# A change to a kernel

A Trainium2 kernel in raw Bass. Each change is traced through the code before it is run; then its result is given, and at the end why.

## The inputs

The reference program's inputs, by name, type and shape:

~~~text
x: float32 [16, 128, 256]
ctx_2048: float32 [16, 128, 512]
g_xattn: float32 [1]
g_ffn: float32 [1]
L0_xattn_Wq: float32 [256, 1024]
L0_xattn_Wkv: float32 [512, 2048]
L0_xattn_null_kv: float32 [2, 64]
L0_xattn_Wout: float32 [1024, 256]
L0_xattn_ln_scale: float32 [256]
L0_xattn_ln_bias: float32 [256]
L0_ffn_w_gate: float32 [768, 256]
L0_ffn_w_up: float32 [768, 256]
L0_ffn_w_down: float32 [256, 768]
~~~

## The kernel

This version passes the check below. Parts that the changes do not touch are left out, as marked.

~~~python
from contextlib import ExitStack
import concourse.bass as bass
from concourse import mybir
ALU = mybir.AluOpType
ACT = mybir.ActivationFunctionType
AX = mybir.AxisListType
F32 = mybir.dt.float32
F32R = mybir.dt.float32r
I16 = mybir.dt.int16
U16 = mybir.dt.uint16
I32 = mybir.dt.int32
P = 128
EPS_LN = 1e-5
EPS_OUT = 1e-6
QMAX = 32767.0
WMAX = 7.0
WBLOCK = 32
MIN_SCALE = 1e-12
RSQRT_MAGIC = 1597463007.0
NEWTON = 3
TERMS = ((0, 0), (0, 1), (1, 0))
def wait(engine, sem, value):
    if not isinstance(value, int) or value > 0:
        engine.wait_ge(sem, value)
class Chain:
    def __init__(self, engine, sem, per):
        self.engine, self.sem, self.per = engine, sem, per
    def start(self, call, done=0):
        self.base, self.k = call * self.per, done
    def count(self, ins):
        self.k += 1
        ins.then_inc(self.sem, 1)
    def wait(self):
        self.engine.wait_ge(self.sem, self.base + self.k)
    def link(self, ins):
        self.count(ins)
        self.wait()
    def end(self):
        assert self.k == self.per, (self.k, self.per)
def gated_cross_attention_ffn(nc, x, ctx, g_xattn, g_ffn, Wq, Wkv, null_kv, Wout, ln_scale, ln_bias,
                              w_gate, w_up, w_down, out):
    B, S, D = x.shape
    C = ctx.shape[1] * ctx.shape[2]
    INNER = Wq.shape[1]
    DH = null_kv.shape[1]
    HEADS = INNER // DH
    I = w_gate.shape[0]
    GB = 2
    NG = B // GB
    TG = GB * S
    KD, KC, KF = D // P, C // P, INNER // P
    NS = KF
    KI = I // P
    NT = B * S // P
    QW = S + 2
    NK = S + 1
    NBK = I * D // P // WBLOCK
    SCALE = float(DH) ** -0.5
    PRO = (["X", "q0", "q2", "q4", "q6", "k0", "k2", "k4", "k6"] +
           ["V00", "V10", "V01", "V11", "X", "W"])
    PRO_BEFORE = {2: 1, 4: 1, 5: 1, 6: 2, 7: 1, 8: 1, 9: 1}
    PLAN = ([["Q0"], ["Q1"], ["Q2"], ["Q3"], ["Q4"], ["Q5", "V00"], ["Q6", "V10"], ["Q7", "X"]],
            ["V01", "V11", "C", "W"])
    PLAN_PENULT = ([["Q0"], ["Q1"], ["Q2"], ["Q3"], ["Q4"], ["V00"], ["Q5"], ["Q6"]], ["V10", "W"])
    PLAN_FINAL = ([["V01"], ["V11"], ["Q7", "F0"], ["F1"], ["F2"], ["F3"], ["F4"], ["F5", "F6"]],
                  ["F7", "F8", "W"])
    BODY, PENULT, FINAL = ([u for step in steps + [tail] for u in step if u != "C"]
                           for steps, tail in (PLAN, PLAN_PENULT, PLAN_FINAL))
    LOOPED = NG - 2
    def units(g):
        if isinstance(g, str):
            return PRO, 0
        if isinstance(g, int) and g == NG - 1:
            return FINAL, len(PRO) + LOOPED * len(BODY) + len(PENULT)
        return (PENULT if isinstance(g, int) and g == LOOPED else BODY), g * len(BODY) + len(PRO)
    def plan(g):
        if isinstance(g, int) and g >= LOOPED:
            return (PLAN_PENULT, PLAN_FINAL)[g - LOOPED]
        return PLAN
    def is_split(kind):
        return kind[0] in "XF"
    def by_scalar(kind, peeled):
        return kind[0] not in "VW" or (kind == "W" and peeled)
    def by_vector_unit(kind):
        return kind[0] in "XFV"
    def before(g, of_pro, of_body, of_penult):
        if isinstance(g, str):
            return 0
        if isinstance(g, int) and g > LOOPED:
            return of_pro + LOOPED * of_body + of_penult
        return g * of_body + of_pro
    def copied(g, pos):
        pro = isinstance(g, str)
        done = sum(by_scalar(k, pro) for k in units(g)[0][:pos + 1])
        return before(g, sum(by_scalar(k, True) for k in PRO), sum(by_scalar(k, False) for k in BODY),
                      sum(by_scalar(k, False) for k in PENULT)) + done
    def low_made(g, pos):
        return before(g, *(sum(map(by_vector_unit, of)) for of in (PRO, BODY, PENULT))) + sum(
            map(by_vector_unit, units(g)[0][:pos + 1]))
    def parity(g, pos):
        if isinstance(g, str) or isinstance(g, int):
            return (units(g)[1] + pos) % 2
        return (len(PRO) + pos) % 2
    def feeds(g):
        return not isinstance(g, int) or g < LOOPED
    x_t = x.rearrange("b s d -> s b d")
    out_t = out.rearrange("b s d -> s b d")
    x2_dram = nc.dram_tensor("x2_scratch", (B, S, D), F32, kind="Internal").ap()
    x2_t = x2_dram.rearrange("b s d -> s b d")
    keep, att, ffn = ExitStack(), ExitStack(), ExitStack()
    with keep:
        stack = [keep]
        def sb(name, shape, dt=F32):
            return stack[0].enter_context(nc.sbuf_tensor(name, shape, dt))
        def sem(name):
            return keep.enter_context(nc.semaphore(name))
        ident = sb("ident", [P, P])
        gates = sb("gates", [P, 2])
        mean_var = sb("mean_var", [P, NT, 2])
        x2_max = sb("x2_max", [P, NT])
        x2_min = sb("x2_min", [P, NT])
        pause = sb("pause", [P, 1])
        spare = sb("spare", [P, 1])
        small = sb("small", [P, 32])
        stack[0] = att
        wv = [sb(f"wv{i}", [P, KC, INNER], F32R) for i in range(2)]
        craw = sb("craw", [P, KC, TG])
        wk = [sb(f"wk{i}", [P, KC, INNER], F32R) for i in range(2)]
        wq = [sb(f"wq{i}", [P, KD, INNER], F32R) for i in range(2)]
        wout = [sb(f"wout{i}", [P, KF, D], F32R) for i in range(2)]
        fraw = sb("fraw", [P, 3, NBK, WBLOCK])
        fint = sb("fint", [P, NBK, WBLOCK], I16)
        fs = sb("fs", [P, 2, NBK])
        qk = sb("qk", [P, NS, 2 * GB, QW])
        v = sb("v", [P, GB, NS, P])
        xnT = [sb(f"xnT{i}", [P, KD, TG], F32R) for i in range(2)]
        ctxT = [sb(f"ctxT{i}", [P, KC, TG], F32R) for i in range(2)]
        wc = sb("wc", [P, D], F32R)
        mean = sb("mean", [P, P], F32R)
        nvb = sb("nvb", [P, DH])
        gs = sb("gs", [P, D])
        gb = sb("gb", [P, D])
        nmax = sb("nmax", [P, 2, 4])
        rowsum = sb("rowsum", [P, 2, 4])
        rinv = sb("rinv", [P, 2, 4])
        bn = sb("bn", [P, 4, 6])
        mv = sb("mv", [P, 4, 2])
        rs = sb("rs", [P, 8, 2])
        xa = sb("xa", [P, GB, D])
        xr = sb("xr", [P, GB, D])
        y = sb("y", [P, GB, D])
        late = ExitStack()
        stack[0] = late
        probs = sb("probs", [P, 2, 4, QW])
        pT = sb("pT", [P, 2, 4, P])
        oT = [sb(f"oT{i}", [P, KF, TG], F32R) for i in range(2)]
        late.close()
        stack[0] = late = ExitStack()
        NST = 7
        STW = 1024
        stage = sb("stage", [P, NST, STW])
        nkw = sb("nkw", [P, NS * GB, 2])
        nvr = [sb(f"nvr{i}", [P, P], F32R) for i in range(2)]
        ncol = sb("ncol", [P, 2])
        late.close()
        att.close()
        CH = 1024
        NCH = KI * B * S // CH
        HC = CH // 2
        GS = 6
        stack[0] = ffn
        early = ExitStack()
        stack[0] = early
        wg = [sb(f"wg{i}", [P, KD, I], F32R) for i in range(2)]
        wu = [sb(f"wu{i}", [P, KD, I], F32R) for i in range(2)]
        early.close()
        stack[0] = ffn
        oI = [sb("oI0", [P, 2, KI, 512], F32R)]
        wd = [sb(f"wd{i}", [P, KI, D], F32R) for i in range(2)]
        early = ExitStack()
        stack[0] = early
        x2all = sb("x2all", [P, NT, D])
        early.close()
        stack[0] = ffn
        up = sb("up", [P, KI, B * S])
        early = ExitStack()
        stack[0] = early
        oI.append(sb("oI1", [P, 2, KI, 512], F32R))
        early.close()
        early = ExitStack()
        stack[0] = early
        oI1_place = sb("oI1_place", [P, 2, KI, 512])
        xlast = sb("xlast", [P, 2, 2, D])
        early.close()
        stack[0] = ffn
        xT = [sb(f"xT{i}", [P, KD, B * S], F32R) for i in range(2)]
        gate = sb("gate", [P, KI, B * S])
        tgi = sb("tgi", [P, GS, HC], I16)
        tsi = sb("tsi", [P, GS, HC], U16)
        tui = sb("tui", [P, 4, CH], I16)
        early = ExitStack()
        stack[0] = early
        tsg = sb("tsg", [P, 4, HC])
        early.close()
        stack[0] = ffn
        tpi = sb("tpi", [P, 4, CH], I16)
        xi = sb("xi", [P, 2, 2, D], I16)
        early = ExitStack()
        stack[0] = early
        xf = sb("xf", [P, 2, 2, D])
        early.close()
        stack[0] = ffn
        yout = sb("yout", [P, 2, 2, D])
        xres = sb("xres", [P, 2, 2, D])
        fa = sb("fa", [P, 4, NT])
        rs3 = sb("rs3", [P, 4, NT])
        amax = sb("amax", [P, 4, 2 * 4 * KI])
        row = sb("row", [P, P])
        ffn.close()
        bank = [keep.enter_context(nc.psum_tensor(f"bank{i}", [P, 512], F32)) for i in range(8)]
        score_bank = [[bank[0], bank[1]], [bank[2], bank[3]]]
        pt_bank, pv_bank = bank[4], bank[5]
        unit_bank = [bank[6], bank[7]]
        stage_in = [sem(f"stage_in{i}") for i in range(NST)]
        wsplit_hi, wsplit_lo = sem("wsplit_hi"), sem("wsplit_lo")
        const_in, const_ready, null_ready = sem("const_in"), sem("const_ready"), sem("null_ready")
        ident_ready, ident_zero, tanh_done = sem("ident_ready"), sem("ident_zero"), sem("tanh_done")
        ctx_hi, ctx_lo = sem("ctx_hi"), sem("ctx_lo")
        x_in, ctx_in, xres_in, x2_out = sem("x_in"), sem("ctx_in"), sem("xres_in"), sem("x2_out")
        xn_ready = sem("xn_ready")
        unit_done, unit_hi, unit_lo, w_free = sem("unit_done"), sem("unit_hi"), sem("unit_lo"), sem("w_free")
        scores_done, max_done, exp_done = sem("scores_done"), sem("max_done"), sem("exp_done")
        rinv_done, norm_done = sem("rinv_done"), sem("norm_done")
        pt_done, pt_copied = sem("pt_done"), sem("pt_copied")
        pv_done, ot_hi, ot_lo = sem("pv_done"), sem("ot_hi"), sem("ot_lo")
        ln1_chain, ln2_chain, ln3_chain = sem("ln1_chain"), sem("ln2_chain"), sem("ln3_chain")
        prep_chain, fchain = sem("prep_chain"), sem("fchain")
        xgb_ready, x2_ready, x2_stats = sem("xgb_ready"), sem("x2_ready"), sem("x2_stats")
        fraw_in = [sem(f"fraw_in{i}") for i in range(3)]
        fint_ready, fw_ready = sem("fint_ready"), sem("fw_ready")
        gm_t, gm_1, scale_ready = sem("gm_t"), sem("gm_1"), sem("scale_ready")
        x2all_in, xaffine, xi_first, xi_ready = sem("x2all_in"), sem("xaffine"), sem("xi_first"), sem("xi_ready")
        xf_ready, xt_done, xt_hi, xt_lo = sem("xf_ready"), sem("xt_done"), sem("xt_hi"), sem("xt_lo")
        gu_done, gu_out, gu_max = sem("gu_done"), sem("gu_out"), sem("gu_max")
        gi_ready, sg_ready, si_ready, p_ready = sem("gi_ready"), sem("sg_ready"), sem("si_ready"), sem("p_ready")
        pi_scalar, pi_pool, ui_ready = sem("pi_scalar"), sem("pi_pool"), sem("ui_ready")
        o_made, o_max, oi_ready = sem("o_made"), sem("o_max"), sem("oi_ready")
        oh_ready, ol_ready = sem("oh_ready"), sem("ol_ready")
        down_done, fin_scaled, y_ready, y_last = sem("down_done"), sem("fin_scaled"), sem("y_ready"), sem("y_last")
        xres_ld = [sem(f"xres_ld{i}") for i in range(2)]
        y_out = [sem(f"y_out{i}") for i in range(2)]
        y_out_last, xlast_in = sem("y_out_last"), sem("xlast_in")
        block = keep.enter_context(nc.Block())
        wq_r = Wq.rearrange("(k p) f -> p k f", p=P)
        wkv_r = Wkv.rearrange("(k p) f -> p k f", p=P)
        wout_r = Wout.rearrange("(k p) f -> p k f", p=P)
        pieces = [([w[:, k, :] for w in wq], wq_r[:, k, :], SCALE, None) for k in range(KD)]
        pieces += [([w[:, k, :] for w in wk], wkv_r[:, k, 0:INNER], 1.0, None) for k in range(KC)]
        pieces += [([w[:, k, :] for w in wv], wkv_r[:, k, INNER:], 1.0, None) for k in range(KC)]
        pieces += [([w[:, 4 * j:4 * j + 4, :] for w in wout], wout_r[:, 4 * j:4 * j + 4, :], 1.0, 4) for j in range(2)]
        NPC = len(pieces)
        READY_Q, READY_K, READY_V = KD, KD + KC, KD + 2 * KC
        def stage_view(i, fold):
            s = stage[:, i % NST, :]
            return s if fold is None else s.rearrange("p (a b) -> p a b", a=fold)
        fw_r = [w.rearrange("(j p) h -> p j h", p=P) for w in (w_gate, w_up, w_down)]
        def unit_view(kind, hl):
            if kind[0] == "Q":
                return qk[:, int(kind[1]), :, 0:S]
            if kind[0] in "qk":
                c, a = int(kind[1]), GB * "qk".index(kind[0])
                return qk[:, c:c + 2, a:a + GB, 0:S]
            if kind[0] == "V":
                b, h = int(kind[1]), int(kind[2])
                return v[:, b, 4 * h:4 * h + 4, :].rearrange("p c d -> p (c d)")
            if kind == "X":
                return xnT[hl][:, :, :]
            i = int(kind[1])
            m, r = i // 3, i % 3
            if m < 2:
                return (wg, wu)[m][hl][:, :, 2 * r * P:(2 * r + 2) * P]
            return wd[hl][:, 2 * r:2 * r + 2, :]
        def unit_psum(kind, bk):
            if kind[0] == "Q":
                return bk[:, :].rearrange("p (a s) -> p a s", s=S)
            if kind[0] in "qk":
                return bk[:, :].rearrange("p (c a s) -> p c a s", c=2, s=S)
            if kind[0] == "V":
                return bk[:, :]
            return bk[:, :].rearrange("p (a s) -> p a s", s=2 * P)
        def gate_piece(n):
            return gate[:, n % KI, n // KI * HC:(n // KI + 1) * HC]
        def by_vector(q):
            return q % 6 == 5
        def pool_made(q):
            return sum(not by_vector(i) for i in range(q + 1))
        def rounded_by_scalar(q):
            return q % 3 != 0
        def up_chunk(q):
            return up[:, :, :].rearrange("p j t -> p (j t)")[:, q * CH:(q + 1) * CH]
        def rounded(engine, q):
            engine.wait_ge(ui_ready, q + 1)
            if rounded_by_scalar(q):
                engine.wait_ge(pi_scalar, sum(rounded_by_scalar(i) for i in range(q + 1)))
            else:
                engine.wait_ge(pi_pool, q // 3 + 1)
        def up_piece(n):
            return up[:, n % KI, n // KI * HC:(n // KI + 1) * HC]
        def oint(n):
            return tui[:, 2 + n % 4 // 2, n % 2 * HC:(n % 2 + 1) * HC]
        @block.sync
        def _(sp):
            sp.dma_start(xa[:, :, :], x_t[:, 0:GB, :]).then_inc(x_in, 16)
            for i, (_, src, _, fold) in enumerate(pieces):
                if i >= NST:
                    sp.wait_ge(wsplit_lo, i - NST + 1)
                sp.dma_start(stage_view(i, fold), src).then_inc(stage_in[i % NST], 16)
                if i == READY_Q - 1:
                    sp.dma_start(craw[:, :, :], ctx[0, :, :, :]).then_inc(ctx_in, 16)
                if i == 6:
                    sp.wait_ge(unit_done, 1)
                    sp.dma_start(xa[:, :, :], x_t[:, GB:2 * GB, :]).then_inc(x_in, 16)
                if i == 7:
                    sp.wait_ge(ctx_lo, 1)
                    sp.dma_start(craw[:, :, :], ctx[1, :, :, :]).then_inc(ctx_in, 16)
            for m in range(3):
                sp.dma_start(fraw[:, m, :, :].rearrange("p n w -> p (n w)").rearrange(
                    "p (j h) -> p j h", j=(KI, KI, 2)[m]), fw_r[m]).then_inc(fraw_in[m], 16)
            def group_dma(g):
                if feeds(g):
                    sp.wait_ge(unit_done, g * len(BODY) + len(PRO) - 1)
                    sp.dma_start(xa[:, :, :], x_t[:, bass.ds((g + 2) * GB, GB), :]).then_inc(x_in, 16)
                    sp.wait_ge(ctx_lo, g + 2)
                    sp.dma_start(craw[:, :, :], ctx[bass.ds(g + 2, 1), :, :, :].rearrange(
                        "o p k t -> p (o k) t")).then_inc(ctx_in, 16)
                if not (isinstance(g, int) and g == 0):
                    sp.wait_ge(x2_ready, g)
                    sp.dma_start(x2_t[:, bass.ds((g - 1) * GB, GB), :], y[:, :, :]).then_inc(x2_out, 16)
                sp.dma_start(xr[:, :, :], x_t[:, bass.ds(g * GB, GB), :]).then_inc(xres_in, 16)
            group_dma(0)
            with sp.Fori(1, LOOPED) as g:
                group_dma(g)
            group_dma(NG - 2)
            group_dma(NG - 1)
            sp.wait_ge(unit_done, units(NG - 1)[1] + FINAL.index("Q7") + 1)
            sp.wait_ge(x2_out, 16 * (NG - 1))
            sp.dma_start(x2all[:, 0:(NG - 1) * GB, :], x2_t[:, 0:(NG - 1) * GB, :]).then_inc(x2all_in, 16)
            sp.wait_ge(x2_ready, NG)
            sp.dma_start(x2_t[:, (NG - 1) * GB:, :], x2all[:, (NG - 1) * GB:, :]).then_inc(x2_out, 16)
            sp.wait_ge(x2_out, 16 * NG)
            sp.wait_ge(xi_ready, NT // 2 - 1)
            def load_residual(t):
                sp.dma_start(xres[:, t % 2, :, :], x2_t[:, 2 * t:2 * t + 2, :]).then_inc(xres_ld[t % 2], 16)
            load_residual(0)
            load_residual(1)
            sp.wait_ge(gu_out, 8 * KI)
            sp.dma_start(xlast[:, :, :, :].rearrange("p t b d -> p (t b) d"),
                         x2_t[:, NT - 4:, :]).then_inc(xlast_in, 16)
            for t in range(NT // 2):
                o = out_t[:, 2 * t:2 * t + 2, :]
                if t < 6:
                    sp.wait_ge(y_ready, t + 1)
                    sp.dma_start(o, yout[:, t % 2, :, :]).then_inc(y_out[t % 2], 16)
                else:
                    sp.wait_ge(y_last, t - 5)
                    sp.dma_start(o, xlast[:, t % 2, :, :]).then_inc(y_out_last, 16)
                if t + 2 < NT // 2 - 2:
# ... lines 368 to 372 left out
        def _(pe):
            mm = nc.tensor.matmul
            def unit_read(g, pos):
                if by_vector_unit(units(g)[0][pos]):
                    pe.wait_ge(unit_lo, low_made(g, pos))
                else:
                    pe.wait_ge(unit_hi, copied(g, pos))
            def unit(g, pos):
# ... lines 381 to 452 left out
                else:
                    pe.wait_ge(w_free, g + 1)
                    for b in range(GB):
                        o = bk[:, b * D:(b + 1) * D]
                        mm(o, mean[:, :], wc[:, :], start=True, stop=False)
                        if b == 0:
                            wait(pe, ot_lo, g * NS + NS)
                        for k in range(KF):
                            for i, (a, w) in enumerate(TERMS):
# ... lines 462 to 464 left out
            def scores(g, c):
                if isinstance(g, int) and g == NG - 1 and f"Q{c}" in FINAL:
                    unit_read(g, FINAL.index(f"Q{c}"))
                wait(pe, exp_done, g * NS + c - 1)
                for b in range(GB):
                    for h in range(2):
                        rows = slice(h * DH, (h + 1) * DH)
                        last = mm(score_bank[c % 2][h][:, b * QW:b * QW + QW], qk[rows, c, b, 0:S],
                                  qk[rows, c, GB + b, 0:QW], start=True, stop=True)
                last.then_inc(scores_done, 1)
            def prob_transposes(g, c):
                pe.wait_ge(norm_done, g * NS + c + 1)
                wait(pe, pt_copied, g * NS + c)
                for u in range(4):
                    last = nc.tensor.transpose(pt_bank[:, u * P:(u + 1) * P], probs[:, c % 2, u, 0:S], ident[:, :])
                last.then_inc(pt_done, 1)
            def values(g, c):
                wait(pe, pt_copied, g * NS + c + 1)
                wait(pe, ot_lo, g * NS + c)
                for b in range(GB):
                    for h in range(2):
                        rows = slice(h * DH, (h + 1) * DH)
                        last = mm(pv_bank[rows, b * S:(b + 1) * S], v[:, b, c, rows],
                                  pT[:, c % 2, 2 * h + b, :], start=True, stop=True)
                last.then_inc(pv_done, 1)
            for pos in range(len(PRO)):
# ... lines 491 to 518 left out
            def global_max(n):
                pe.wait_ge(gm_t, n + 1)
                nc.tensor.transpose(bank[0][:, 0:P], small[:, 0:1].to_broadcast([P, P]), ident[:, :]).then_inc(gm_1, 1)
            def x_transposes(t):
                pe.wait_ge(xf_ready, t + 1)
                if t >= 2:
                    pe.wait_ge(xt_lo, t - 1)
                for k in range(KD):
                    for b in range(2):
                        last = nc.tensor.transpose(unit_bank[t % 2][:, (2 * k + b) * P:(2 * k + b + 1) * P],
                                                   xf[:, t % 2, b, k * P:(k + 1) * P], ident[:, :])
                last.then_inc(xt_done, 1)
# ... lines 531 to 569 left out
        def _(act):
            act_copy = ACT.Copy
            def high(dst, src, scale=1.0):
                return nc.scalar.activation(dst, src, act_copy, scale=scale)
            def split(g, pos):
                seq, first = units(g)
                kind = seq[pos]
                if not by_scalar(kind, isinstance(g, str)):
                    return
                act.wait_ge(unit_done, first + pos + 1)
                if kind == "W":
                    high(wc[:, :], unit_bank[parity(g, pos)][:, 0:D]).then_inc(unit_hi, 1)
                else:
                    high(unit_view(kind, 0), unit_psum(kind, unit_bank[parity(g, pos)])).then_inc(unit_hi, 1)
            def exps(g, c):
                act.wait_ge(max_done, g * NS + c + 1)
                wait(act, pt_done, g * NS + c - 1)
                for u in range(4):
                    h, b = u // 2, u % 2
                    last = nc.scalar.activation(probs[:, c % 2, u, 0:NK],
                                                score_bank[c % 2][h][:, b * QW:b * QW + NK], ACT.Exp,
                                                bias=nmax[:, c % 2, u:u + 1], accum_out=rowsum[:, c % 2, u:u + 1])
                last.then_inc(exp_done, 1)
            def out_high(g, c):
                wait(act, pv_done, g * NS + c + 1)
                high(oT[0][:, c, :], pv_bank[:, 0:TG]).then_inc(ot_hi, 1)
            def ctx_high(n, units_before):
                act.wait_ge(ctx_in, (n + 1) * 16)
                wait(act, unit_done, units_before)
                high(ctxT[0][:, :, :], craw[:, :, :]).then_inc(ctx_hi, 1)
            npos = [0]
# ... lines 601 to 646 left out
            def x_float(t):
                act.wait_ge(xi_ready if t else xi_first, max(t, 1))
                if t >= 2:
                    act.wait_ge(xt_done, t - 1)
                high(xf[:, t % 2, :, :], xi[:, t % 2, :, :]).then_inc(xf_ready, 1)
            def x_high(t):
                act.wait_ge(xt_done, t + 1)
                high(xT[0][:, :, t * TG:(t + 1) * TG],
                     unit_bank[t % 2][:, :].rearrange("p (k s) -> p k s", k=KD)).then_inc(xt_hi, 1)
            def gu(m, n):
                tg, j = n // KI, n % KI
                q = m * 4 * KI + n
                act.wait_ge(gu_done, q + 1)
                nc.scalar.activation((gate, up)[m][:, j, tg * 512:(tg + 1) * 512], bank[2 + q % 4][:, :],
                                     act_copy).then_inc(gu_out, 1)
# ... lines 662 to 681 left out
            def sigmoid(q):
                n = HC if q < 4 * KI else 1
                act.wait_ge(gi_ready, q + 1)
                if q >= 4 and by_vector(q - 4):
                    act.wait_ge(p_ready, q - 3)
                elif q >= 4:
                    act.wait_ge(si_ready, pool_made(q - 4))
                nc.scalar.activation(tsg[:, q % 4, 0:n], tgi[:, q % GS, 0:n], ACT.Sigmoid,
                                     scale=small[:, 10:11]).then_inc(sg_ready, 1)
            for q in range(4):
                gu(1, q)
# ... lines 693 to 696 left out
            def up_integers(q):
                if q >= 4:
                    act.wait_ge(o_made, q - 3)
                nc.scalar.activation(tui[:, q % 4, :], up_chunk(q), act_copy, scale=small[:, 12:13]).then_inc(ui_ready, 1)
            act.wait_ge(scale_ready, 2)
            for q in range(4):
                up_integers(q)
            act.wait_ge(scale_ready, 3)
            for q in range(NCH):
                if rounded_by_scalar(q):
                    if q >= 4:
                        act.wait_ge(o_made, q - 3)
                    nc.scalar.activation(tpi[:, q % 4, :], gate_c[:, q * CH:(q + 1) * CH], act_copy,
                                         scale=small[:, 16:17]).then_inc(pi_scalar, 1)
                if q >= 4:
                    up_integers(q)
            def finish(t):
                act.wait_ge(down_done, 2 * t + 2)
                if t >= 2:
                    act.wait_ge(y_out[t % 2], 16 * (t // 2))
                for b in range(2):
                    last = high(yout[:, t % 2, b, :], bank[(2 * t + b) % 8][:, 0:D], small[:, 20:21])
                last.then_inc(fin_scaled, 1)
            act.wait_ge(scale_ready, 5)
            for n in range(4 * KI):
                act.wait_ge(oi_ready, n + 1)
                tg, j = n // KI, n % KI
                if tg >= 2 and j == 0:
# ... lines 725 to 731 left out
        def _(dve):
            V = nc.vector
            def low(dst, src, hi, f=1.0):
                if f == 1.0:
                    return V.tensor_tensor(dst, src, hi.bitcast(F32), ALU.subtract)
                return V.scalar_tensor_tensor(out=dst, in0=src, scalar=f, in1=hi.bitcast(F32), op0=ALU.mult,
                                              op1=ALU.subtract)
            def rsqrt_start(link, var, r, eps):
                link(V.tensor_scalar(r[1], var, eps, None, ALU.add))
                link(V.tensor_scalar(r[0].bitcast(I32), r[1].bitcast(I32), -0.5, RSQRT_MAGIC, ALU.mult, ALU.add))
                newton(link, r)
            def newton(link, r):
                link(V.scalar_tensor_tensor(out=r[2], in0=r[0], scalar=-0.5, in1=r[0], op0=ALU.mult, op1=ALU.mult))
                link(V.tensor_tensor(r[2], r[2], r[1], ALU.mult))
                link(V.scalar_tensor_tensor(out=r[0], in0=r[2], scalar=1.5, in1=r[0], op0=ALU.add, op1=ALU.mult))
            def rsqrt_end(link, r):
                for _ in range(NEWTON - 1):
                    newton(link, r)
            def settle():
                V.memset(pause[:, :], 0.0)
            NRS = 2 + 3 * NEWTON
# ... lines 753 to 755 left out
            def ln_stats(n):
                dve.wait_ge(x_in, (n + 1) * 16)
                ln1.start(n)
                for b in range(GB):
                    last = V.bn_stats(bn[:, b, :], xa[:, b, :])
                ln1.link(last)
                settle()
                for b in range(GB):
                    last = V.bn_aggr(mv[:, b, :], bn[:, b, :])
                ln1.link(last)
            def ln_rstd():
                r = [rs[:, i, :] for i in range(3)]
                rsqrt_start(ln1.link, mv[:, 0:2, 1], r, EPS_LN)
                rsqrt_end(ln1.link, r)
                ln1.end()
            def ln_apply():
                for b in range(GB):
                    last = V.tensor_scalar(xa[:, b, :], xa[:, b, :], mv[:, b, 0:1], rs[:, 0, b:b + 1],
                                           ALU.subtract, ALU.mult)
                last.then_inc(xn_ready, 1)
# ... lines 776 to 792 left out
            def ctx_low(n):
                dve.wait_ge(ctx_hi, n + 1)
                low(ctxT[1][:, :, :], craw[:, :, :], ctxT[0][:, :, :]).then_inc(ctx_lo, 1)
            def attention_stats(g, dst):
# ... lines 797 to 805 left out
                if not final:
                    maxima(g + 1, 1)
                ln2.wait()
                settle()
                for b in range(GB):
                    last = V.bn_aggr(mv[:, 2 + b, :], bn[:, 2 + b, :])
                ln2.link(last)
                if not final:
                    wait(dve, x2_out, g * 16)
                for b in range(GB):
                    last = V.scalar_tensor_tensor(out=dst[:, b, :], in0=bk[:, b * D:(b + 1) * D],
# ... lines 817 to 819 left out
            def attention_rstd(g):
                ln2.start(g, 2)
                rsqrt_start(ln2.link, mv[:, 2:4, 1], [rs[:, 4 + i, :] for i in range(3)], EPS_OUT)
            def attention_norm(g, dst):
                rsqrt_end(ln2.link, [rs[:, 4 + i, :] for i in range(3)])
                ln2.end()
                dve.wait_ge(w_free, g + 2)
                dve.wait_ge(xgb_ready, g + 1)
                for b in range(GB):
                    last = V.scalar_tensor_tensor(out=dst[:, b, :], in0=dst[:, b, :], scalar=rs[:, 4, b:b + 1],
                                                  in1=xr[:, b, :], op0=ALU.mult, op1=ALU.add)
                last.then_inc(x2_ready, 1)
# ... lines 832 to 844 left out
            def x2_range(g, src):
                V.tensor_reduce(x2_max[:, bass.ds(g * GB, GB)], src, AX.X, ALU.max)
                V.tensor_reduce(x2_min[:, bass.ds(g * GB, GB)], src, AX.X, ALU.min).then_inc(x2_stats, 1)
            def maxima(g, c):
                dve.wait_ge(scores_done, g * NS + c + 1)
                for h in range(2):
                    last = V.tensor_reduce(nmax[:, c % 2, 2 * h:2 * h + 2],
                                           score_bank[c % 2][h][:, 0:GB * QW].rearrange(
                                               "p (b s) -> p b s", b=GB)[:, :, 0:NK],
                                           AX.X, ALU.max, negate=True)
                last.then_inc(max_done, 1)
            def inverse_sums(g, c):
                wait(dve, exp_done, g * NS + c + 1)
                V.reciprocal(rinv[:, c % 2, :], rowsum[:, c % 2, :]).then_inc(rinv_done, 1)
            def prob_copy(g, c):
                dve.wait_ge(pt_done, g * NS + c + 1)
                V.tensor_copy(pT[:, c % 2, :, :],
                              pt_bank[:, :].rearrange("p (u s) -> p u s", u=4)).then_inc(pt_copied, 1)
            def out_low(g, c):
                dve.wait_ge(ot_hi, g * NS + c + 1)
                low(oT[1][:, c, :], pv_bank[:, 0:TG], oT[0][:, c, :]).then_inc(ot_lo, 1)
            def weight_scales(m):
                dve.wait_ge(fraw_in[m], 16)
                wait(dve, fw_ready, m)
                w = fraw[:, m, :, :]
                V.tensor_reduce(fs[:, 0, :], w, AX.X, ALU.max, apply_absolute_value=True).then_inc(fchain, 1)
                dve.wait_ge(fchain, 3 * m + 1)
                V.tensor_scalar(fs[:, 0, :], fs[:, 0, :], 1.0 / WMAX, MIN_SCALE, ALU.mult, ALU.max).then_inc(fchain, 1)
                dve.wait_ge(fchain, 3 * m + 2)
                V.reciprocal(fs[:, 1, :], fs[:, 0, :]).then_inc(fchain, 1)
                dve.wait_ge(fchain, 3 * m + 3)
            def weight_integers(m):
                bc = fs[:, 1, :].rearrange("p (n o) -> p n o", o=1).to_broadcast([P, NBK, WBLOCK])
                V.tensor_tensor(fint[:, :, :], fraw[:, m, :, :], bc, ALU.mult).then_inc(fint_ready, 1)
            def weight_values(m):
                bc = fs[:, 0, :].rearrange("p (n o) -> p n o", o=1).to_broadcast([P, NBK, WBLOCK])
                dve.wait_ge(fint_ready, m + 1)
                V.tensor_tensor(fraw[:, m, :, :], fint[:, :, :], bc, ALU.mult).then_inc(fw_ready, 1)
# ... lines 883 to 888 left out
            def constants():
                dve.wait_ge(tanh_done, 1)
                dve.wait_ge(prep_chain, 2)
                V.tensor_scalar(gs[:, :], gs[:, :], gates[:, 0:1], None, ALU.mult)
                V.tensor_scalar(gb[:, :], gb[:, :], gates[:, 0:1], None, ALU.mult).then_inc(const_ready, 1)
                V.tensor_scalar(nkw[:, :, 0:1], nkw[:, :, 0:1], ncol[:, 0:1], None, ALU.add)
                V.tensor_copy(nvr[0][:, :], ncol[:, 1:2].to_broadcast([P, P])).then_inc(prep_chain, 1)
                dve.wait_ge(prep_chain, 3)
                V.tensor_copy(qk[:, :, GB:2 * GB, S:QW],
                              nkw[:, :, :].rearrange("p (c b) t -> p c b t", b=GB)).then_inc(null_ready, 1)
                low(nvr[1][:, :], ncol[:, 1:2].to_broadcast([P, P]), nvr[0][:, :]).then_inc(null_ready, 1)
# ... lines 900 to 970 left out
                    maxima(g + 1, 0)
                    inverse_sums(g + 1, 0)
                out_low(g, NS - 1)
                for u in tail:
                    if u == "C":
                        ctx_low(g + 2)
                        continue
                    split(g, pos)
                    pos += 1
                    if u in ("V01", "V10", "F8") and not first:
                        x2_range(g - 1, y[:, :, :])
                attention_stats(g, last2 if final else y)
            last2 = x2all[:, (NG - 1) * GB:, :]
            group(0)
            with dve.Fori(1, LOOPED) as g:
                group(g)
            group(NG - 2)
            group(NG - 1)
            attention_rstd(NG - 1)
            attention_norm(NG - 1, last2)
            g = NG - 1
            dve.wait_ge(x2_ready, NG)
            x2_statistics(g, last2)
            x2_range(g, last2)
            fc = [9]
            def link(ins):
                fc[0] += 1
                ins.then_inc(fchain, 1)
                dve.wait_ge(fchain, fc[0])
            def s1(i):
                return small[:, i:i + 1]
            def scale_of_row(n, s, factor_q):
                dve.wait_ge(gm_1, n + 1)
                link(V.tensor_scalar(row[:, :], bank[0][:, 0:P], factor_q, MIN_SCALE, ALU.mult, ALU.max,
                                     accum_out=s1(s)))
            dve.wait_ge(x2_stats, 2 * NG)
            r = [rs3[:, i, :] for i in range(3)]
            rsqrt_start(link, mean_var[:, :, 1], r, EPS_LN)
            rsqrt_end(link, r)
            link(V.tensor_tensor(fa[:, 0, :], x2_max[:, :], mean_var[:, :, 0], ALU.subtract))
            link(V.tensor_tensor(fa[:, 1, :], mean_var[:, :, 0], x2_min[:, :], ALU.subtract))
            link(V.tensor_tensor(fa[:, 0, :], fa[:, 0, :], fa[:, 1, :], ALU.max))
            link(V.tensor_tensor(fa[:, 0, :], fa[:, 0, :], rs3[:, 0, :], ALU.mult))
            V.reduce_max(s1(0), fa[:, 0, :], AX.X).then_inc(gm_t, 1)
            scale_of_row(0, 4, 1.0 / QMAX)
            link(V.reciprocal(s1(5), s1(4)))
            link(V.tensor_scalar(fa[:, 2, :], rs3[:, 0, :], s1(5), None, ALU.mult))
            link(V.scalar_tensor_tensor(out=fa[:, 3, :], in0=mean_var[:, :, 0], scalar=-1.0, in1=fa[:, 2, :],
                                        op0=ALU.mult, op1=ALU.mult))
            V.memset(pause[:, :], 0.0).then_inc(xaffine, 1)
            dve.wait_ge(x2all_in, 16)
            for b in range(2):
                last = V.tensor_scalar(xi[:, 0, b, :], x2all[:, b, :], fa[:, 2, b:b + 1], fa[:, 3, b:b + 1],
                                       ALU.mult, ALU.add)
            last.then_inc(xi_first, 1)
            def x_low(t):
                dve.wait_ge(xt_hi, t + 1)
                low(xT[1][:, :, t * TG:(t + 1) * TG], unit_bank[t % 2][:, :].rearrange("p (k s) -> p k s", k=KD),
                    xT[0][:, :, t * TG:(t + 1) * TG]).then_inc(xt_lo, 1)
            def gu_maximum(m, n):
                tg, j = n // KI, n % KI
                q = m * 4 * KI + n
                dve.wait_ge(gu_out, q + 1)
                src = (gate, up)[m][:, j, tg * 512:(tg + 1) * 512]
                if m == 0:
                    V.tensor_reduce(amax[:, 0, n:n + 1], src, AX.X, ALU.max)
                    return V.tensor_reduce(amax[:, 0, 4 * KI + n:4 * KI + n + 1], src, AX.X, ALU.min, negate=True)
                return V.tensor_reduce(amax[:, 1, n:n + 1], src, AX.X, ALU.max, apply_absolute_value=True)
            def scale_column(src):
                V.reduce_max(s1(0), src, AX.X).then_inc(gm_t, 1)
            def scale_values(n, factor_q, s, r, factor):
                scale_of_row(n, s, factor_q)
                link(V.reciprocal(s1(3), s1(s)))
                V.tensor_scalar(s1(r), s1(3), factor, None, ALU.mult).then_inc(scale_ready, 1)
            def scale(n, src, factor_q, s, r, factor):
                scale_column(src)
                scale_values(n, factor_q, s, r, factor)
            link(V.tensor_scalar(s1(7), s1(4), 1.0 / QMAX, None, ALU.mult))
            for t in range(2):
                x_low(t)
            for n in range(4 * KI):
                last = gu_maximum(0, n)
                if n in (1, 3):
                    x_low(2 + n // 2)
                if n in (KI - 1, 2 * KI - 1):
                    x_low(4 + 2 * (n // KI))
                    x_low(5 + 2 * (n // KI))
            link(last)
            link(V.reduce_max(s1(6), amax[:, 0, 0:4 * KI], AX.X))
            scale(1, amax[:, 0, :], s1(7), 10, 11, s1(4))
            link(V.tensor_scalar(s1(14), s1(10), 1.0 / 65536.0, None, ALU.mult))
            link(V.tensor_scalar(s1(8), s1(14), 1.0 / QMAX, None, ALU.mult))
            gate_c = gate[:, :, :].rearrange("p j t -> p (j t)")
            up_c = up[:, :, :].rearrange("p j t -> p (j t)")
            ahead = 5
            for q in range(ahead):
                gu_maximum(1, q).then_inc(gu_max, 1)
            for q in range(4 * KI):
                if by_vector(q):
                    dve.wait_ge(sg_ready, q + 1)
                    link(V.tensor_scalar(tsi[:, q % GS, :], tsg[:, q % 4, :], 65536.0, None, ALU.mult))
                else:
                    dve.wait_ge(si_ready, pool_made(q))
                V.tensor_tensor_reduce(gate_piece(q), tgi[:, q % GS, :], tsi[:, q % GS, :], -1.0, 0.0,
                                       ALU.mult, ALU.max, amax[:, 2, q:q + 1]).then_inc(p_ready, 1)
                if q + ahead < 4 * KI:
                    gu_maximum(1, q + ahead).then_inc(gu_max, 1)
                if q == 4 * KI - 4:
                    dve.wait_ge(gu_max, 4 * KI)
                    scale_column(amax[:, 1, 0:4 * KI])
                if q == 4 * KI - 2:
                    scale_values(2, s1(7), 13, 12, s1(4))
            dve.wait_ge(si_ready, pool_made(4 * KI))
            V.tensor_tensor(amax[:, 2, 4 * KI:4 * KI + 1], tgi[:, 4 * KI % GS, 0:1], tsi[:, 4 * KI % GS, 0:1],
                            ALU.mult).then_inc(p_ready, 1)
            dve.wait_ge(p_ready, 4 * KI + 1)
            scale(3, amax[:, 2, 0:4 * KI + 1], s1(8), 15, 16, s1(14))
            link(V.tensor_scalar(s1(17), s1(15), s1(13), None, ALU.mult))
            link(V.tensor_scalar(s1(9), s1(17), 1.0 / QMAX, None, ALU.mult))
            link(V.tensor_scalar(s1(22), s1(17), -1.0, None, ALU.mult))
            def product_maximum(q):
                dve.wait_ge(o_made, q + 1)
                return V.tensor_reduce(amax[:, 3, q:q + 1], up_chunk(q), AX.X, ALU.max, apply_absolute_value=True)
            for q in range(NCH):
                rounded(dve, q)
                V.tensor_tensor(up_chunk(q), tpi[:, q % 4, :], tui[:, q % 4, :], ALU.mult).then_inc(o_made, 1)
                if q:
                    product_maximum(q - 1).then_inc(o_max, 1)
            product_maximum(NCH - 1).then_inc(o_max, 1)
            dve.wait_ge(o_max, NCH)
            scale(4, amax[:, 3, 0:NCH], s1(9), 18, 19, s1(22))
            V.tensor_scalar(s1(20), s1(18), gates[:, 1:2], None, ALU.mult).then_inc(scale_ready, 1)
            dve.wait_ge(scale_ready, 5)
            def o_integers(n):
                wait(dve, ol_ready, n - 3)
                V.tensor_scalar(oint(n), up_piece(n), s1(19), None, ALU.mult).then_inc(oi_ready, 1)
            for n in range(2):
                o_integers(n)
            for n in range(4 * KI):
                tg, j = n // KI, n % KI
                if n + 2 < 4 * KI:
                    o_integers(n + 2)
                dve.wait_ge(oh_ready, n + 1)
                low(oI[1][:, tg % 2, j, :], oint(n), oI[0][:, tg % 2, j, :]).then_inc(ol_ready, 1)
            for t in range(6, 8):
                dve.wait_ge(down_done, 2 * t + 2)
                dve.wait_ge(xlast_in, 16)
                for b in range(2):
                    last = V.scalar_tensor_tensor(out=xlast[:, t % 2, b, :], in0=bank[(2 * t + b) % 8][:, 0:D],
                                                  scalar=s1(20), in1=xlast[:, t % 2, b, :], op0=ALU.mult, op1=ALU.add)
                last.then_inc(y_last, 1)
        @block.gpsimd
        def _(pool):
            G = nc.gpsimd
            row = lambda a: a.rearrange("(o n) -> o n", o=1)
            G.memset(ident[:, :], 0.0).then_inc(ident_zero, 1)
            pool.wait_ge(ident_zero, 1)
            G.affine_select(out=ident[:, :], in_=ident[:, :], compare_op=ALU.not_equal, fill=1.0, base=0,
                            pattern=[[-1, P]], channel_multiplier=1).then_inc(ident_ready, 1)
            pool.dma_start(gates[:, 0:1], row(g_xattn).to_broadcast([P, 1])).then_inc(const_in, 16)
            pool.dma_start(gates[:, 1:2], row(g_ffn).to_broadcast([P, 1])).then_inc(const_in, 16)
            pool.dma_start(gs[:, :], row(ln_scale).to_broadcast([P, D])).then_inc(const_in, 16)
            pool.dma_start(gb[:, :], row(ln_bias).to_broadcast([P, D])).then_inc(const_in, 16)
            pool.dma_start(nvb[:, :], null_kv[1:2, :].to_broadcast([P, DH])).then_inc(const_in, 16)
            with nc.allow_non_contiguous_dma(reason="one null key and value, 128 numbers"):
                for h in range(2):
                    pool.dma_start(ncol[h * DH:(h + 1) * DH, :], null_kv.rearrange("t d -> d t")).then_inc(const_in, 16)
            def normalise(g, c):
                pool.wait_ge(rinv_done, g * NS + c + 1)
                G.tensor_tensor(probs[:, c % 2, :, 0:S], probs[:, c % 2, :, 0:S],
                                rinv[:, c % 2, :].rearrange("p (u o) -> p u o", o=1).to_broadcast([P, 4, S]),
                                ALU.mult).then_inc(norm_done, 1)
            normalise(0, 0)
            pool.wait_ge(const_ready, 1)
            def group(g):
                for c in range(1, NS):
                    if c == 6:
                        pool.wait_ge(xres_in, 16 * (g + 1))
                        G.tensor_tensor(xr[:, :, :], xr[:, :, :],
                                        gb[:, :].rearrange("p (o d) -> p o d", o=1).to_broadcast([P, GB, D]),
                                        ALU.add).then_inc(xgb_ready, 1)
                    normalise(g, c)
                if not (isinstance(g, int) and g == NG - 1):
                    normalise(g + 1, 0)
            group(0)
            with pool.Fori(1, LOOPED) as g:
                group(g)
            group(NG - 2)
            group(NG - 1)
            pool.wait_ge(xaffine, 1)
            pool.wait_ge(x2all_in, 16)
            for t in range(1, NT // 2):
                if t >= 2:
                    pool.wait_ge(xf_ready, t - 1)
                for b in range(2):
                    n = 2 * t + b
                    last = G.tensor_scalar(xi[:, t % 2, b, :], x2all[:, n, :], fa[:, 2, n:n + 1], fa[:, 3, n:n + 1],
                                           ALU.mult, ALU.add)
                last.then_inc(xi_ready, 1)
            gate_c = gate[:, :, :].rearrange("p j t -> p (j t)")
            up_c = up[:, :, :].rearrange("p j t -> p (j t)")
            pool.wait_ge(scale_ready, 1)
            def gate_integers(q):
                if q >= GS:
                    pool.wait_ge(p_ready, q - GS + 1)
                n, src = (HC, gate_piece(q)) if q < 4 * KI else (1, small[:, 6:7])
                G.tensor_scalar(tgi[:, q % GS, 0:n], src, small[:, 11:12], 1.0, ALU.mult,
                                ALU.mult).then_inc(gi_ready, 1)
            def sigmoid_integers(q):
                n = HC if q < 4 * KI else 1
                pool.wait_ge(sg_ready, q + 1)
                G.tensor_scalar(tsi[:, q % GS, 0:n], tsg[:, q % 4, 0:n], 65536.0, 1.0, ALU.mult,
                                ALU.mult).then_inc(si_ready, 1)
            for q in range(4):
                gate_integers(q)
            for q in range(4 * KI + 1):
                if not by_vector(q):
                    sigmoid_integers(q)
                if q + 4 <= 4 * KI:
                    gate_integers(q + 4)
            pool.wait_ge(scale_ready, 3)
            for q in range(0, NCH, 3):
                if q >= 4:
                    pool.wait_ge(o_made, q - 3)
                G.tensor_scalar(tpi[:, q % 4, :], gate_c[:, q * CH:(q + 1) * CH], small[:, 16:17], 1.0,
                                ALU.mult, ALU.mult).then_inc(pi_pool, 1)
            def finish(t):
                pool.wait_ge(fin_scaled, t + 1)
                pool.wait_ge(xres_ld[t % 2], 16 * (t // 2 + 1))
                G.tensor_tensor(yout[:, t % 2, :, :], yout[:, t % 2, :, :], xres[:, t % 2, :, :],
                                ALU.add).then_inc(y_ready, 1)
            for t in range(6):
                finish(t)
_INS = ['x', 'ctx_2048', 'g_xattn', 'g_ffn', 'L0_xattn_Wq', 'L0_xattn_Wkv', 'L0_xattn_null_kv', 'L0_xattn_Wout',
        'L0_xattn_ln_scale', 'L0_xattn_ln_bias', 'L0_ffn_w_gate', 'L0_ffn_w_up', 'L0_ffn_w_down']
def kernel(**inputs):
    import numpy as _np
    import concourse.bacc as _bacc
    from concourse import mybir as _mybir
    from concourse.bass_utils import run_bass_kernel_spmd as _run
    nc = _bacc.Bacc("TRN2", target_bir_lowering=False, num_devices=1)
    arrays, args = {}, []
    for name in _INS:
        a = _np.asarray(inputs[name])
        if name == "ctx_2048":
            pairs, tokens, width = a.shape[0] // 2, a.shape[1], a.shape[2]
            a = a.reshape(pairs, 2, tokens, width // P, P).transpose(0, 4, 3, 1, 2)
            a = a.reshape(pairs, P, width // P, 2 * tokens)
        a = _np.ascontiguousarray(a)
        arrays[f"in_{name}"] = a
        args.append(nc.dram_tensor(f"in_{name}", a.shape, _mybir.dt.from_np(a.dtype), kind="ExternalInput").ap())
    shape = arrays["in_x"].shape
    args.append(nc.dram_tensor("out_0", shape, _mybir.dt.float32, kind="ExternalOutput").ap())
# ... lines 1224 to 1226 left out
~~~

## The check

Each version is built for the chip and then run in the instruction-level simulator with its race detector on. The run must end, and the outputs must be finite and agree with the reference within bounds. A version can fail by a data race, a semaphore race, a deadlock, NaN or inf, wrong values, a read of memory that it has not written, or a refusal by the build. The simulator fills memory that was never written with NaN and refuses most reads of bytes that still belong to an earlier tile.

## Change 1, to the kernel above

~~~diff
--- before.py
+++ after.py
@@ -192,6 +192,10 @@
         oI1_place = sb("oI1_place", [P, 2, KI, 512])
         xlast = sb("xlast", [P, 2, 2, D])
         early.close()
+        early = ExitStack()
+        stack[0] = early
+        negated = sb("negated", [P, 2, CH])
+        early.close()
         stack[0] = ffn
         xT = [sb(f"xT{i}", [P, KD, B * S], F32R) for i in range(2)]
         gate = sb("gate", [P, KI, B * S])
@@ -244,7 +248,7 @@
         gu_done, gu_out, gu_max = sem("gu_done"), sem("gu_out"), sem("gu_max")
         gi_ready, sg_ready, si_ready, p_ready = sem("gi_ready"), sem("sg_ready"), sem("si_ready"), sem("p_ready")
         pi_scalar, pi_pool, ui_ready = sem("pi_scalar"), sem("pi_pool"), sem("ui_ready")
-        o_made, o_max, oi_ready = sem("o_made"), sem("o_max"), sem("oi_ready")
+        o_made, oi_ready = sem("o_made"), sem("oi_ready")
         oh_ready, ol_ready = sem("oh_ready"), sem("ol_ready")
         down_done, fin_scaled, y_ready, y_last = sem("down_done"), sem("fin_scaled"), sem("y_ready"), sem("y_last")
         xres_ld = [sem(f"xres_ld{i}") for i in range(2)]
@@ -1088,17 +1092,15 @@
             link(V.tensor_scalar(s1(17), s1(15), s1(13), None, ALU.mult))
             link(V.tensor_scalar(s1(9), s1(17), 1.0 / QMAX, None, ALU.mult))
             link(V.tensor_scalar(s1(22), s1(17), -1.0, None, ALU.mult))
-            def product_maximum(q):
-                dve.wait_ge(o_made, q + 1)
-                return V.tensor_reduce(amax[:, 3, q:q + 1], up_chunk(q), AX.X, ALU.max, apply_absolute_value=True)
             for q in range(NCH):
                 rounded(dve, q)
-                V.tensor_tensor(up_chunk(q), tpi[:, q % 4, :], tui[:, q % 4, :], ALU.mult).then_inc(o_made, 1)
-                if q:
-                    product_maximum(q - 1).then_inc(o_max, 1)
-            product_maximum(NCH - 1).then_inc(o_max, 1)
-            dve.wait_ge(o_max, NCH)
-            scale(4, amax[:, 3, 0:NCH], s1(9), 18, 19, s1(22))
+                wait(dve, o_made, q - 1)
+                V.tensor_tensor_reduce(negated[:, q % 2, :], tpi[:, q % 4, :], tui[:, q % 4, :], -1.0, 0.0, ALU.mult, ALU.max,
+                                       amax[:, 3, NCH + q:NCH + q + 1])
+                V.tensor_tensor_reduce(up_chunk(q), tpi[:, q % 4, :], tui[:, q % 4, :], 1.0, 0.0, ALU.mult, ALU.max,
+                                       amax[:, 3, q:q + 1]).then_inc(o_made, 1)
+            dve.wait_ge(o_made, NCH)
+            scale(4, amax[:, 3, 0:2 * NCH], s1(9), 18, 19, s1(22))
             V.tensor_scalar(s1(20), s1(18), gates[:, 1:2], None, ALU.mult).then_inc(scale_ready, 1)
             dve.wait_ge(scale_ready, 5)
             def o_integers(n):
~~~

### Trace

1. The hunks.
   - Hunk 1: a new SBUF tensor `negated` [P, 2, CH], in a scope that opens after `oI1_place`/`xlast` close and closes before `xT`.
   - Hunk 2: the semaphore `o_max` is no longer created.
   - Hunk 3a: `product_maximum` goes, with its `o_made` waits, its `tensor_reduce` with absolute value, and the `o_max` increments and wait.
   - Hunk 3b: the single product per chunk becomes two `tensor_tensor_reduce`. The first writes `negated[:, q % 2, :]` and `amax[:, 3, NCH+q]`. The second writes `up_chunk(q)` and `amax[:, 3, q]` and increments `o_made`. A wait `wait(dve, o_made, q - 1)` is new.
   - Hunk 3c: the final wait is on `o_made` at NCH, and `scale(4, ...)` reads `amax[:, 3, 0:2 * NCH]`.

2. Shapes. `unit_view` slices `wg` with `2*r*P:(2*r+2)*P` for r up to 2, and `unit_psum` gives halves of 2*P columns, so I = 768, KI = 6 and D = 256. `finish` and the tail loop cover t = 0..7, so NT = 16 and B*S = 2048. NCH = 6*2048/1024 = 12.

3. Place of `negated`. It starts right after `up`, where `oI1`, `oI1_place` and `xT0` also start. It takes 2*1024*4 = 8192 bytes. `xT0` is 2*2048*4 = 16384 bytes, `oI1` is 2*6*512*4 = 24576, and `xlast` lies at offsets 24576 to 28672. `negated` therefore overlays the k = 0 half of `xT0` and the first third of `oI1`, and misses `xlast`. The scope closes before `xT` is allocated, so later addresses do not move and the peak does not grow. The DMA into `xlast`, released by `gu_out` at 8*KI, cannot meet it.

4. Can `negated` overwrite `xT0` while TensorE still reads it? The readers of `xT0` are the gate/up matmuls, and `x_low` on VectorE. The first `negated` write comes after the loop whose `gu_maximum(1, q + ahead)` runs to n = 23, where q = 24 + 23 = 47 and the wait is `dve.wait_ge(gu_out, 48)`. ScalarE makes that increment in `gu` after `act.wait_ge(gu_done, q + 1)`, here 48. The PSUM page has matmuls complete in program order, so the last `gu_done` covers all matmul reads. ScalarE's `x_high` writes are upstream as well, since `x_low` waited `xt_hi`. The PE issue lines for gate/up are left out; the 48 count rests on the printed `gu`. The order holds through PE, ScalarE and VectorE.

5. Does `oI1` collide afterwards? Its writer is VectorE: `low(oI[1][:, tg % 2, j, :], ...)`, after `dve.wait_ge(o_made, NCH)`. The last `negated` writes are at q = 10 and 11. The first reduce of chunk 11 carries no increment, but the second one behind it does. The TensorE page calls the VectorE queue strict FIFO, and the VectorE page says the next op does not start until the pipe empties. The twelfth increment, which fires on completion of the later instruction, thus follows the earlier write. TensorE reads `oI1` only after that data is made. Nobody reads `negated` itself, so no stale value matters.

6. Slots of `negated`, run by hand.
   - q = 0: slot 0, the wait value is -1, and `wait` skips a non-positive integer.
   - q = 1: slot 1, value 0, skipped.
   - q = 2: slot 0 again, waits `o_made >= 1`, which chunk 0's second reduce gives after its first.
   - q = 6: slot 0, waits 5, so chunks 0..4 are complete, including the last user q = 4.
   - q = 11: slot 1, waits 10, so chunks 0..9 are complete, including q = 9.

   The rewrite of a slot is covered at each trip.

7. Does the wait on VectorE's own semaphore stall, or can it be met by others? Only the second reduce increments `o_made`, once per chunk, so before chunk q there are q increments issued and q-1 is always reachable. For q = 4, `rounded(dve, 4)` needs `ui_ready` 5, and ScalarE's `up_integers(4)` waits `o_made >= 1`; GpSimd's q = 6 waits 3 and q = 9 waits 6. All are produced by earlier chunks, with no cycle. The count at the end is 12, equal to NCH.

8. Reuse of `tpi` and `tui`. ScalarE writes slot q % 4 after `o_made >= q - 3`, meaning chunk q-4 completed. Two instructions now read the slot, and the increment is on the later one. Were it on the first, the second read would be exposed; it is not. GpSimd uses the same threshold `q - 3` for `tpi`.

9. Does `up_chunk(q)` get overwritten before ScalarE has read it? `rounded` begins with `engine.wait_ge(ui_ready, q + 1)`, issued before both reduces, and the read in `up_integers(q)` carries that increment. The removed `product_maximum` was a further reader of `up_chunk`; without it the only later reader is `o_integers`, which runs after `o_made >= 12` on VectorE. The wait removed with it leaves no dependent unprotected.

10. Arithmetic. What do the scale and initial value do? The passing gate line uses -1.0, 0.0, mult, max, writing `gate_piece`. `s1(22)` is `s1(17)` times -1, which undoes a negated product, so the scale reaches the output. The gate's positive peak is supplied separately by the extra column `4 * KI` from `small[:, 6:7]`, which is needed just because the reduce sees the negated values. The reduction is thus max(0, scaled product).
    - `amax[:, 3, q]` gets max(0, p) and `amax[:, 3, 12+q]` gets max(0, -p).
    - The maximum over 24 columns is max |p|, the same as the removed absolute reduce over 12.
    - Scaling by 1.0 or -1.0 changes no magnitude, and the product of two int16 values is rounded to fp32 in the same way.
    - `up_chunk` keeps its sign, so `s1(19)` with factor `s1(22)` still fits.

11. Bounds and initial contents of `amax`. It is [P, 4, 48]; row 3 columns 0..23 are all written in the loop: q = 0 writes 12 and 0, q = 11 writes 23 and 11. `scale_column` reads exactly 0:24. Columns 24..47 of row 3 stay unread.

12. Is the read of `amax` ordered? Columns 0..11 and 12..23 come from accumulator outputs on the same engine. The VectorE page warns that a statistic read by the next op without a semaphore is stale. Here `dve.wait_ge(o_made, NCH)` stands between them, after the last reduce, and the negative column of chunk 11 was written by an instruction one earlier in the FIFO. The warning is answered.

13. Legality. All operands are SBUF, start at partition 0, and are 2-D, with 1024 elements except for the accumulator, which has one. Inputs are int16, output and accumulator fp32. The gate line uses the same instruction with int16 and uint16 inputs. No two SBUF inputs start in different quadrants. The two back-to-back reduces share no data, and each starts from 0.0.

14. Leftovers of `o_max`. Printed uses were the two increments and one wait, all removed. Some PE, ScalarE and sync lines are left out and cannot be read; no printed line outside VectorE names it. `fchain` counting in `link` is untouched, as `o_max` was never in it.

15. Weighing. No fault was found on the printed lines. The riskiest new access is the first write of `negated` over `xT0`, closed by the `gu_out` wait of 48 in `gu_maximum(1, 23)`; next is the unsignalled first reduce, closed by the `o_made` increment on the second. The version is expected to pass.

Verdict before the run: it passes the check (chance of passing: 89 in 100).

### Result

The version passed the check.

## Why change 1 passed

A near version failed with a data race:

~~~text
RaceCondition: Single-core race (core 0)
WRITE(negated) without proper synchronization with prior op WRITE(negated) which is DVE instruction #973, but this WRITE is only synchronized with DVE instructions through #972.
Prior Instruction I-4547 : DVE TENSOR_TENSOR_REDUCE_MULT_MAX wait:S[pi_pool]>=1 out=[dt.float32@negated_set:[[1024, 128], [1, 1024]], dt.float32@amax_set+156:[[192, 128], [1, 1]]] in=[dt.int16@tpi_set:[[4096, 128], [1, 1024]], dt.int16@tui_set:[[4096, 128], [1, 1024]], 0, -1] isa_opcode=174 verify=True op_name=TENSOR_TENSOR_REDUCE_MULT_MAX rd1_en=True subdim=0 shape=CustomDveShape.TTSS imm2=0.0 row=1 perf_max=0 stateful=False 
[cut]
~~~

From that version to this one:

~~~diff
--- before.py
+++ after.py
@@ -195,5 +195,5 @@
         early = ExitStack()
         stack[0] = early
-        negated = sb("negated", [P, CH])
+        negated = sb("negated", [P, 2, CH])
         early.close()
         stack[0] = ffn
@@ -1095,5 +1095,6 @@
             for q in range(NCH):
                 rounded(dve, q)
-                V.tensor_tensor_reduce(negated[:, :], tpi[:, q % 4, :], tui[:, q % 4, :], -1.0, 0.0, ALU.mult, ALU.max,
+                wait(dve, o_made, q - 1)
+                V.tensor_tensor_reduce(negated[:, q % 2, :], tpi[:, q % 4, :], tui[:, q % 4, :], -1.0, 0.0, ALU.mult, ALU.max,
                                        amax[:, 3, NCH + q:NCH + q + 1])
                 V.tensor_tensor_reduce(up_chunk(q), tpi[:, q % 4, :], tui[:, q % 4, :], 1.0, 0.0, ALU.mult, ALU.max,
~~~

The change is most fragile where `negated` is written again. No instruction reads it, but each write still has to be ordered after the previous write to the same bytes.

The near version had one `[P, CH]` buffer and no wait on `o_made` by VectorE between chunks. The message names the prior write: `amax_set+156` is 3*48 + 12, so chunk 0's first reduce, #973. The refused write is synchronized only through #972. It is likely chunk 1's first reduce, since `rounded(dve, 1)` waits on ScalarE's work and not on `o_made`.

The passing version alternates `negated[:, q % 2, :]` and adds `wait(dve, o_made, q - 1)`. Chunk 1 uses the other slot. Chunk 2 returns to slot 0 after `o_made >= 1`, which the later reduce of chunk 0 signals. Chunk 11 waits for 10, past chunk 9. The rule comes from the message: queue order on VectorE alone does not order two writes for the checker.

The overlay on `xT0` is closed by `dve.wait_ge(gu_out, q + 1)` at 48, and that on `oI1` by `dve.wait_ge(o_made, NCH)`. The positive and negated maxima in 24 columns of `amax` replace the absolute maximum.

On a chip the near version's rewrite of an unread buffer would probably be harmless; this is not run.

The trace in hindsight. The forecast was right. Step 6 decided it: its slot table (q = 2 waits 1, q = 6 waits 5, q = 11 waits 10) recounts correctly and covers exactly the rewrite that failed in the near version. Step 13 is false in "share no data": both reduces read the same `tpi[:, q % 4, :]` and `tui[:, q % 4, :]`; only their outputs are disjoint, which is harmless. Step 5 overstates its ground: the Trainium skill's VectorE page calls the pipeline flush a gap between starts and not a data-visibility fence, and says that a next op that is not held starts earlier. Step 15 ranked the `xT0` overlay first and left the slot rewrite out, although the near version broke there. Steps 4 and 14 rested partly on left-out TensorE, ScalarE and sync lines; the pass settles those doubts for the checker. It also settles that the increment on the second reduce covers the unsignalled first one. The message's row of 192 floats and offset 156 confirm 48 columns and NCH = 12.

To carry over. When a VectorE instruction gains a throwaway output in a loop, check that each rewrite of that buffer follows a semaphore wait or an explicit drain covering its previous write, even if nobody reads it; with two slots, the wait may lag one chunk behind.
